# A change to a kernel

A Trainium2 kernel in raw Bass. Each change is traced through the code before it is run; then its result is given, and at the end why.

## The inputs

From the reference program:

~~~python
kernel_name = 'mk_gnn_ffn_d2_gnn_r32_44c3b0'
~~~

The reference program's inputs, by name, type and shape:

~~~text
x: float32 [3125, 256]
src: int32 [53125]
dst: int32 [53125]
edge_attr_64: float32 [53125, 64]
L0_gnn_Wq: float32 [256, 256]
L0_gnn_Wk: float32 [256, 256]
L0_gnn_Wv: float32 [256, 256]
L0_gnn_We: float32 [64, 8]
L0_gnn_Wo: float32 [256, 256]
L0_gnn_bo: float32 [256]
L0_ffn_W1: float32 [256, 1024]
L0_ffn_b1: float32 [1024]
L0_ffn_Wg: float32 [1024, 8]
L0_ffn_bg: float32 [8]
L0_ffn_Wd: float32 [8, 1024, 256]
L0_ffn_bd: float32 [8, 256]
L1_gnn_W1: float32 [256, 256]
L1_gnn_W2: float32 [256, 256]
L1_gnn_b: float32 [256]
L1_ffn_Wr: float32 [256, 8]
L1_ffn_br: float32 [8]
L1_ffn_ln_g: float32 [8, 256]
L1_ffn_ln_b: float32 [8, 256]
L1_ffn_W1: float32 [8, 256, 1024]
L1_ffn_b1: float32 [8, 1024]
L1_ffn_W2: float32 [8, 1024, 256]
L1_ffn_b2: float32 [8, 256]
~~~

## The kernel

This version passes the check below. Parts that the changes do not touch are left out, as marked.

~~~python
from contextlib import ExitStack
import concourse.bass as bass
from concourse import mybir
F32 = mybir.dt.float32
BF16 = mybir.dt.bfloat16
I32 = mybir.dt.int32
ALU = mybir.AluOpType
ACT = mybir.ActivationFunctionType
AX = mybir.AxisListType
N_NODES, D = 3125, 256
N_EDGES, ED = 53125, 64
H, DH = 8, 32
# ... lines 13 to 15 left out
G = 5
NG = T // G
E = 128
# ... lines 19 to 23 left out
GI = 4
NK = J // G
EITER = NK // GI
AHEAD = 2
R = 42
# ... lines 29 to 32 left out
S = 128
# ... lines 34 to 41 left out
class Order:
    def __init__(self, sem):
        self.sem, self.n, self.base = sem, 0, 0
    def link(self, eng, ins):
        ins.then_inc(self.sem, 1)
        self.n += 1
        eng.wait_ge(self.sem, self.base + self.n)
    def turn(self, i, per):
        self.base, self.start, self.per = i * per, self.n, per
    def leave(self, turns):
        assert self.n - self.start == self.per, (self.n - self.start, self.per)
        self.base, self.n = 0, self.start + turns * self.per
def build(nc, x, src, dst, edge_attr_64, L0_gnn_Wq, L0_gnn_Wk, L0_gnn_Wv, L0_gnn_We, L0_gnn_Wo, L0_gnn_bo,
# ... lines 55 to 57 left out
    def sb(ctx, name, shape, dt=F32):
        return ctx.enter_context(nc.sbuf_tensor(name, shape, dt))
    def sb_high(ctx, name, shape, dt=F32):
        return ctx.enter_context(nc.sbuf_tensor(name, shape, dt, side="right"))
    def ps(ctx, name, shape, dt=F32):
        return ctx.enter_context(nc.psum_tensor(name, shape, dt))
    def sem(name):
        return top.enter_context(nc.semaphore(name))
# ... lines 66 to 69 left out
    with top:
# ... lines 71 to 77 left out
        f_rows = dram("f_rows", [N_NODES, D])
# ... lines 79 to 88 left out
        before = sb(top, "before", [E, E])
        ones = sb(top, "ones", [128, 128])
        rank8 = sb(top, "rank8", [P, T, X])
        src_i = sb(top, "src_i", [E, J], I32)
        dst_i = sb(top, "dst_i", [E, J], I32)
        dst_f = sb(top, "dst_f", [E, J])
        same = sb(top, "same", [E, J])
# ... lines 96 to 117 left out
        dve_order = Order(sem("dve_order"))
        act_order = Order(sem("act_order"))
        pool_order = Order(sem("pool_order"))
        s_group = [sem(f"group{n}_gathered") for n in range(NG)]
        GATHER = 16 * G
        carrier = sem("carrier")
# ... lines 124 to 131 left out
        def normalise(v, src_tile, dst_tile):
            v.sem_inc(carrier, 1)
# ... lines 134 to 136 left out
            v.sem_inc(carrier, 1)
# ... lines 138 to 140 left out
            dve_order.link(v, nc.vector.tensor_scalar(variance[:], mean_var[:, :, 1], LN_EPS, None, ALU.add))
# ... lines 142 to 152 left out
        def fetch_turned(tT, psum):
            for b in range(3):
                n = min(4, G * KD - 4 * b)
                last = nc.scalar.activation(tT[:, 4 * b:4 * b + n, :].rearrange("p n c -> p (n c)"),
                                            psum[:, b, 0:n * P], ACT.Copy)
# ... lines 158 to 176 left out
        s_kst = sem("k_stored")
# ... lines 178 to 181 left out
        s_got = [sem(f"rows{g}_gathered") for g in range(GI)]
        qr_ctx = ExitStack()
        qr = sb_high(qr_ctx, "qr", [E, GI, G, D])
        with ExitStack() as st:
# ... lines 186 to 193 left out
            prev_i = sb(st, "prev_i", [E, 1], I32)
# ... lines 195 to 198 left out
            rank_g = sb(st, "rank_g", [NK, G * ET])
            base_f = sb(st, "base_f", [NK, G])
            base_g = sb(st, "base_g", [NK, G], I32)
            base_p = sb(st, "base_p", [NK, G])
            local_g = sb(st, "local_g", [NK, G * E], BF16)
            src_g = sb(st, "src_g", [NK, G * ET], I32)
            src_gf = sb(st, "src_gf", [NK, G * ET])
# ... lines 206 to 213 left out
            dst_hi = sb(st, "dst_hi", [E, J], I32)
# ... lines 215 to 227 left out
            pos_i = sb(st, "pos_i", [P, T], I32)
            psT = ps(st, "psT0", [128, 3, 512])
            psQ = ps(st, "psQ0", [128, 2, 512])
            psR = ps(st, "psR0", [128, 2, 512])
            psP = ps(st, "psP0", [128, 512])
# ... lines 233 to 237 left out
            def _(sp):
# ... lines 239 to 254 left out
                sp.dma_start(src_g[0:NK - 1, :], src[0:(NK - 1) * G * ET].rearrange("(k e) -> k e", k=NK - 1)).then_inc(s_src, 16)
                sp.dma_start(src_g[NK - 1:NK, 0:N_EDGES - (NK - 1) * G * ET],
                             src[(NK - 1) * G * ET:N_EDGES].rearrange("(k e) -> k e", k=1)).then_inc(s_src, 16)
                sp.dma_start(src_i[0:FULL, :], src[0:FULL * J].rearrange("(p j) -> p j", p=FULL)).then_inc(s_srcp, 16)
                sp.dma_start(src_i[FULL:FULL + 1, 0:REST], rest(src)).then_inc(s_srcp, 16)
# ... lines 260 to 262 left out
                sp.dma_start(rank_g[:], ranks[0:ET * J].rearrange("(k e) -> k e", k=NK)).then_inc(s_rankd, 16)
# ... lines 264 to 270 left out
                sp.dma_start(locals_[0:NK * G * E].rearrange("(k e) -> k e", k=NK), local_g[:]).then_inc(s_localst, 16)
                sp.dma_start(locals_[NK * G * E:(NK + 1) * G * E].rearrange("(k e) -> k e", k=1), local_g[NK - 1:NK, :])\
# ... lines 273 to 282 left out
            def _(pool):
# ... lines 284 to 311 left out
                for g in range(AHEAD):
                    for u in range(G):
                        nc.gpsimd.indirect_dma_start(out=qr[:, g, u, :], out_offset=None, in_=q_rows,
                                                     in_offset=bass.IndirectOffsetOnAxis(ap=src_t[:, g, u:u + 1], axis=0))\
                          .then_inc(s_got[g], 16)
                pool.wait_ge(s_pos, 1)
                for t in range(T):
                    if t % G == 0:
                        pool.wait_ge(s_klo, t // G + 1)
                    nc.gpsimd.indirect_dma_start(out=k_rows, out_offset=bass.IndirectOffsetOnAxis(ap=pos_i[:, t:t + 1], axis=0),
                                                 in_=k3[:, t].rearrange("p c d -> p (c d)"), in_offset=None).then_inc(s_kst, 16)
                pool.wait_ge(s_kst, 16 * T)
            @block.scalar
            def _(act):
# ... lines 326 to 340 left out
                def fetch_normed(i):
                    act.wait_ge(s_tr0, i + 1)
                    for b in range(3):
                        n = min(4, G * KD - 4 * b)
                        at = i * G * KD + 4 * b
                        last = nc.scalar.activation(nT[:, at:at + n, :].rearrange("p n c -> p (n c)"), psT[:, b, 0:n * P], ACT.Copy)
                    last.then_inc(s_t0, 1)
                def fetch_queries(i):
                    for t in range(i * G, (i + 1) * G):
                        act.wait_ge(s_q0, t + 1)
                        nc.scalar.activation(x0[:, t, :], psQ[0:P, t % 2, 0:D], ACT.Copy, scale=DH ** -0.5).then_inc(s_q0e, 1)
                def first_part(i):
                    if i >= 2:
                        act.wait_ge(s_krem, i - 1)
                    for u in range(G):
                        act.wait_ge(s_k0, i * G + u + 1)
                        nc.scalar.activation(k_f[:, i % 2, u, :], psQ[0:P, (i * G + u) % 2, 0:D], ACT.Copy)\
                          .then_inc(s_k0e, 1)
                    act.wait_ge(s_k0e, i * G + G + 2)
                    nc.scalar.activation(k3[:, i * G:(i + 1) * G, 0, :], k_f[:, i % 2], ACT.Copy).then_inc(s_khi, 1)
                def middle_part(i):
                    act.wait_ge(s_krem, i + 1)
                    nc.scalar.activation(k3[:, i * G:(i + 1) * G, 1, :], k_r[:, i % 2], ACT.Copy).then_inc(s_kmid, 1)
# ... lines 364 to 379 left out
            def _(pe):
# ... lines 381 to 426 left out
                for u in range(G):
                    last = nc.tensor.transpose(psP[0:ET, u * NK:(u + 1) * NK], src_gf[:, u * ET:(u + 1) * ET], ident[0:NK, 0:NK])
# ... lines 429 to 446 left out
            def _(v):
                link = lambda ins: dve_order.link(v, ins)
# ... lines 449 to 501 left out
                nc.vector.memset(src_g[64:NK, :], 0).then_inc(s_pad, 1)
                nc.vector.memset(src_i[96:E, :], 0).then_inc(s_pad, 1)
                nc.vector.memset(same[:, 0:1], 0.0)
# ... lines 505 to 511 left out
                link(nc.vector.tensor_tensor(same[:, 1:J], dst_f[:, 1:J], dst_f[:, 0:J - 1], ALU.is_equal))
                nc.vector.tensor_tensor(begins[:, 0:1], dst_f[:, 0:1], prev_f[:], ALU.not_equal)
                link(nc.vector.tensor_scalar(begins[:, 1:J], same[:, 1:J], -1.0, 1.0, ALU.mult, ALU.add))
# ... lines 515 to 541 left out
                nc.vector.tensor_tensor(by_tile(local_g)[:, :, 0:ET], by_tile(rank_g), base_p[:].unsqueeze(2).to_broadcast([NK, G, ET]),
# ... lines 543 to 546 left out
                nc.vector.tensor_copy(src_t[0:ET, 0:NK], psP[0:ET, 0:J].rearrange("p (u k) -> p k u", u=G)).then_inc(s_srck, 1)
# ... lines 548 to 570 left out
        with ExitStack() as st:
            we2 = sb(st, "we2", [2 * ED, 2 * H])
            src_s = sb(st, "src_s", [E, GI, G], I32)
# ... lines 574 to 589 left out
            psE = ps(st, "psE1", [128, 2, 512])
            psS = ps(st, "psS1", [128, 2, 512])
            psC = ps(st, "psC1", [128, 512])
            psK = ps(st, "psK1", [128, 3, 512])
# ... lines 594 to 610 left out
            def _(sp):
# ... lines 612 to 614 left out
                def load_ea(i, g, tail):
                    at = bass.ds((i * GI * G + g * G) * ED, G * ED)
# ... lines 617 to 623 left out
                def load_locals(i, g):
                    sp.wait_ge(s_kt, i * GI + g + 2)
                    sp.wait_ge(s_kta, i * GI + g + 2)
                    sp.dma_start(loc[:, (g + 1) % GI, :], locals_[bass.ds((i * GI + g + 1) * G * E, G * E)]
                                 .partition_broadcast(3 * R)).then_inc(s_loc[(g + 1) % GI], 16)
                last_i, last_g = REST // G // GI, REST // G % GI
                with sp.Fori(0, last_i) as i:
# ... lines 631 to 636 left out
                with sp.Fori(last_i + 1, EITER) as i:
# ... lines 638 to 648 left out
            def _(pool):
                def gather(n, g):
                    pool.wait_ge(s_staged, n + g - AHEAD + 1)
                    pool.sem_inc(s_open, 1)
                    for u in range(G):
                        nc.gpsimd.indirect_dma_start(
                            out=qr[:, g, u, :], out_offset=None, in_=q_rows,
                            in_offset=bass.IndirectOffsetOnAxis(ap=src_s[:, g, u:u + 1], axis=0)).then_inc(s_got[g], 16)
                for g in range(AHEAD, GI):
                    gather(0, g)
                with pool.Fori(1, EITER) as i:
                    for g in range(GI):
                        gather(i * GI, g)
                for s in sems0:
                    pool.sem_clear(s)
            @block.scalar
            def _(act):
# ... lines 666 to 670 left out
                def stage(at, g):
                    nc.scalar.activation(src_s[:, g, :], src_t[:, at, :].rearrange("p a u -> p (a u)"), ACT.Copy)\
                      .then_inc(s_staged, 1)
                def k_onehots(slot, k_slot, turn):
                    act.wait_ge(s_loc[slot], 16 * (turn + 1))
                    act.wait_ge(s_kta, turn * GI + slot + GI)
                    act.sem_inc(carrier, 1)
# ... lines 678 to 680 left out
                    act.wait_ge(s_kabs, turn * GI + slot + 1)
                    act.sem_inc(carrier, 1)
# ... lines 683 to 689 left out
                with act.Fori(0, EITER) as i:
                    for g in range(GI):
                        act.wait_ge(s_free, i * GI + g + AHEAD + 1)
                        act.sem_inc(carrier, 1)
                        stage(bass.ds(i * GI + g + AHEAD, 1), (g + AHEAD) % GI)
                        act.wait_ge(s_ead, i * GI + g + 1 + GI)
                        nc.scalar.activation(eaT[:, g, 0:2 * E], psE[:, g % 2, 0:2 * E], ACT.Copy)
                        nc.scalar.activation(eaT[0:ED, g, 2 * E:3 * E], psE[0:ED, g % 2, 2 * E:3 * E], ACT.Copy)\
# ... lines 698 to 700 left out
                        act.sem_inc(carrier, 1)
                        nc.scalar.activation(score[:, :, bass.ds(i * GI * G + g * G, G)].rearrange("p h u -> p u h"),
                                             psS[:, g % 2, 0:G * H].rearrange("p (u h) -> p u h", h=H), ACT.Copy)\
                          .then_inc(s_esk, 1)
                for h in range(H):
                    act.wait_ge(s_dT, h + 1)
                    for c, (a, b) in enumerate(CHUNKS):
                        if b - a < CH:
                            nc.scalar.activation(turned[0:CH, h, 0:c, :].rearrange("t c q -> t (c q)"),
                                                 psK[0:CH, h % 3, 0:c * ET], ACT.Copy)
                            last = nc.scalar.activation(turned[0:b - a, h, c, :], psK[0:b - a, h % 3, c * ET:(c + 1) * ET], ACT.Copy)
                    last.then_inc(s_dk, 1)
            @block.tensor
            def _(pe):
# ... lines 715 to 719 left out
                with pe.Fori(0, EITER) as i:
                    for g in range(GI):
                        _, first = nc.values_load_multi_w_load_instructions(
                            base_i[0:1, bass.ds(i * GI * G + g * G, G)], engines=[mybir.EngineType.PE], min_val=0, max_val=KB - CB)
# ... lines 724 to 734 left out
                        for m, (a, b) in enumerate(BANKS):
                            pe.wait_ge(s_kfree, (i * GI + g) * 3 + m + 1)
                            for u in range(a, b):
                                for c in range(CB):
                                    last = nc.tensor.matmul(psK[:, m, (u - a) * D:(u - a + 1) * D],
                                                            oh_k[:, K_SLOT[g], c, u * E:(u + 1) * E],
                                                            kp[:, bass.ds(first[u] + c, 1), :].rearrange("p a d -> p (a d)"),
# ... lines 742 to 758 left out
                pe.wait_ge(s_free, GI + NK)
# ... lines 760 to 766 left out
            def _(v):
                def k_onehots(slot, k_slot, turn):
                    v.wait_ge(s_loc[slot], 16 * (turn + 1))
# ... lines 770 to 778 left out
                dve_order.link(v, last)
                for n in range(2):
                    dve_order.link(v, nc.vector.tensor_scalar(k_at[:], rank_p[:] if n == 0 else k_at[:], part_of[:, n:n + 1], None, ALU.add))
                dve_order.link(v, nc.vector.tensor_copy(src_f[:], src_i[:]))
                dve_order.link(v, nc.vector.tensor_scalar(lo[:], src_f[:], -float(P // 2), 1.0 / P, ALU.add, ALU.mult))
                dve_order.link(v, nc.vector.tensor_scalar(hi[:], lo[:], MAGIC, None, ALU.add))
                dve_order.link(v, nc.vector.tensor_scalar(hi[:], hi[:], MAGIC, None, ALU.subtract))
                dve_order.link(v, nc.vector.scalar_tensor_tensor(lo[:], hi[:], -float(P), src_f[:], ALU.mult, ALU.add))
                dve_order.link(v, nc.vector.tensor_scalar(k_neg[:], k_at[:], -1.0, None, ALU.mult))
# ... lines 788 to 790 left out
                with v.Fori(0, EITER) as i:
                    for g in range(GI):
                        at = bass.ds(i * GI * G + g * G, G)
# ... lines 794 to 806 left out
                        v.sem_inc(carrier, 1)
# ... lines 808 to 810 left out
                dve_order.link(v, nc.vector.tensor_copy(counts[:, 0, :], psC[0:P, 0:T]))
                dve_order.link(v, nc.vector.tensor_scalar(counts[0:1, 0, 0:1], counts[0:1, 0, 0:1], -float(PADS), None, ALU.add))
# ... lines 813 to 819 left out
        s_next, s_rows, s_cont = sem("next_loaded"), sem("heads_tails"), sem("carry_on_made")
        s_rowsT, s_lr, s_lrT = (sem(n) for n in ("rows_turned", "reach_made", "reach_turned"))
        s_dotz = sem("dots_zeroed")
# ... lines 823 to 825 left out
        s_wv, s_v0, s_v0e = sem("v_w_loaded"), sem("v0_done"), sem("v0_fetched")
        s_dot, s_xback, s_targets, s_m, s_ex, s_sums, s_sumst, s_over = (sem(n) for n in (
            "dots_loaded", "x_back", "targets_ready", "shifted", "exp_done", "sums_ready", "sums_stored", "over_done"))
        with ExitStack() as st:
            fmax = sb(st, "fmax", [E, H, J])
            rmax = sb(st, "rmax", [E, H, J])
            sums = sb(st, "sums", [E, J, H])
            next_i = sb(st, "next_i", [E, 1], I32)
# ... lines 834 to 846 left out
            psV = ps(st, "psV2", [128, 2, 512])
            psR = ps(st, "psR2", [128, 512])
            psL = ps(st, "psL2", [128, 512])
            psO = ps(st, "psO2", [128, 512])
# ... lines 851 to 853 left out
            def _(sp):
                sp.wait_ge(s_dotz, 1)
                for a, b in ((0, 112), (112, ET)):
                    sp.dma_start(dot[a:b], dot_rows.rearrange("h (p j) -> p h j", p=ET)[a:b]).then_inc(s_dot, 16)
                sp.wait_ge(s_next, 1)
                sp.dma_start(next_i[0:FULL - 1, :], dst[0:FULL * J].rearrange("(p j) -> p j", p=FULL)[1:FULL, 0:1],
                             allow_slow_non_contiguous=True).then_inc(s_next, 16)
                sp.dma_start(next_i[FULL - 1:FULL, :], dst[FULL * J:FULL * J + 1].rearrange("(p j) -> p j", p=1),
                             allow_slow_non_contiguous=True).then_inc(s_next, 16)
                sp.wait_ge(s_dot, 32)
                for a, b in HALVES:
                    sp.dma_start(x_sb[a:b], rows_of_tiles(x)[a:b]).then_inc(s_xback, 16)
                sp.dma_start(bo[:], L0_gnn_bo.partition_broadcast(P)).then_inc(s_xback, 16)
                sp.wait_ge(s_sums, 1)
                sp.dma_start(expsum_rows.rearrange("(p j) h -> p (j h)", p=E), sums[:].rearrange("p j h -> p (j h)")).then_inc(s_sumst, 16)
                sp.wait_ge(s_sumst, 16)
            @block.gpsimd
            def _(pool):
                nc.gpsimd.iota(carry_on[:], pattern=[[P, T], [1, P]], base=0, channel_multiplier=0,
                               allow_small_or_imprecise_dtypes=True).then_inc(s_targets, 1)
                for s in sems1:
                    pool.sem_clear(s)
                pool.wait_ge(s_sumst, 16)
                for t in range(G):
                    nc.gpsimd.indirect_dma_start(out=den[:, t, :], out_offset=None, in_=expsum_rows,
                                                 in_offset=bass.IndirectOffsetOnAxis(ap=end_i[:, t:t + 1], axis=0))\
                      .then_inc(s_group[0], 16)
            @block.scalar
            def _(act):
                act.dma_start(w_v[:], L0_gnn_Wv.rearrange("(k p) d -> p k d", p=128)).then_inc(s_wv, 16)
                act.sem_inc(s_v0e, 2)
                for t in range(T):
                    act.wait_ge(s_v0, t + 1)
                    nc.scalar.activation(v_sb[:, t, :], psV[0:P, t % 2, 0:D], ACT.Copy).then_inc(s_v0e, 1)
                for h in range(H):
                    act.wait_ge(s_m, h + 1)
                    nc.scalar.activation(fmax[:, h, :], rmax[:, h, :], ACT.Exp).then_inc(s_ex, 1)
            @block.tensor
            def _(pe):
                pe.wait_ge(s_wv, 16)
                for t in range(T):
                    pe.wait_ge(s_v0e, t + 1)
                    for k in range(KD):
                        last = nc.tensor.matmul(psV[0:P, t % 2, 0:D], nT[:, t * KD + k, :], w_v[:, k, :],
                                                start=(k == 0), stop=(k == KD - 1))
                    last.then_inc(s_v0, 1)
                pe.wait_ge(s_rows, 1)
                for n in range(4):
                    last = nc.tensor.transpose(psR[0:H, n * E:(n + 1) * E], cols[:, n, :], ident[:])
                last.then_inc(s_rowsT, 1)
                pe.wait_ge(s_lr, 1)
                for n in range(2):
                    last = nc.tensor.transpose(psL[:, n * H:(n + 1) * H], ext[:, 2 + n, :], ident[0:H, 0:H])
                last.then_inc(s_lrT, 1)
                pe.wait_ge(s_sums, 1)
                pe.wait_ge(s_cont, 1)
                for t in range(T):
                    last = nc.tensor.matmul(psO[0:P, t * H:(t + 1) * H], carry_on[:, t, :], sums[:, J - 1, :],
                                            start=True, stop=True)
                last.then_inc(s_over, 1)
            @block.vector
            def _(v):
                link = lambda ins: dve_order.link(v, ins)
# ... lines 917 to 921 left out
                nc.vector.tensor_scalar(apart[:, 0:J], same[:], -1.0, BIG, ALU.add, ALU.mult)
# ... lines 923 to 968 left out
                for h in range(H):
                    v.wait_ge(s_ex, h + 1)
                    last = nc.vector.tensor_tensor_scan(sums[:, :, h], same[:], fmax[:, h, :], 0.0, ALU.mult, ALU.add)
# ... lines 972 to 978 left out
        s_w3, s_agg, s_trA, s_tA, s_trB, s_tB, s_o3, s_n3, s_kept3, s_h3, s_ge3, s_lg3, s_lg3e = (sem(n) for n in (
            "w3_loaded", "agg_ready", "agg_turned", "aggT_ready", "n3_turned", "n3T_ready", "o3_done", "n3_ready", "n3_kept",
            "h3_done", "gelu3_done", "logits3_done", "logits3_kept"))
        s_lgT, s_res, s_fold = sem("logits_turned"), sem("residual_ready"), sem("fold_made")
        s_tok = [sem(f"tokens{n}_stored") for n in range(2)]
        HALF = (313, 312)
        with ExitStack() as st:
# ... lines 986 to 995 left out
            psT = ps(st, "psT3", [128, 3, 512])
            psO = ps(st, "psO3", [128, 3 * 512])
            psH = ps(st, "psH3", [128, 2, 512])
            block = st.enter_context(nc.Block())
            @block.sync
            def _(sp):
                sp.dma_start(wo[:], L0_gnn_Wo.rearrange("(k p) d -> p k d", p=128)).then_inc(s_w3, 16)
                sp.dma_start(w1[:], L0_ffn_W1.rearrange("(k p) d -> p k d", p=128)).then_inc(s_w3, 16)
                sp.dma_start(wg[:], L0_ffn_Wg.rearrange("(k p) d -> p k d", p=128)).then_inc(s_w3, 16)
                sp.dma_start(gate_b[:], L0_ffn_bg.partition_broadcast(P)).then_inc(s_w3, 16)
                with sp.Fori(0, NG) as i:
                    sp.wait_ge(s_kept3, i + 1)
                    for a, b in HALVES:
                        sp.dma_start(rows_of_tiles(tok0)[a:b, bass.ds(i * G, G), :], n_sb[a:b, bass.ds(i * G, G), :])\
                          .then_inc(s_tok[0], 16)
                sp.wait_ge(s_w3, 64)
            @block.gpsimd
            def _(pool):
                for t in range(G, T):
                    nc.gpsimd.indirect_dma_start(out=den[:, t, :], out_offset=None, in_=expsum_rows,
                                                 in_offset=bass.IndirectOffsetOnAxis(ap=end_i[:, t:t + 1], axis=0))\
                      .then_inc(s_group[t // G], 16)
            @block.vector
            def _(v):
                def weights(i):
                    tiles = slice(i * G, (i + 1) * G)
                    link = lambda ins: dve_order.link(v, ins)
# ... lines 1023 to 1029 left out
                def weigh(i):
                    tiles = bass.ds(i * G, G)
# ... lines 1032 to 1035 left out
                def update(i):
                    tiles = bass.ds(i * G, G)
                    v.wait_ge(s_o3, i + 1)
                    dve_order.link(v, nc.vector.tensor_tensor(x_sb[:, tiles, :], x_sb[:, tiles, :],
# ... lines 1040 to 1042 left out
                    dve_order.link(v, normalise(v, lambda u: x_sb[:, bass.ds(i * G + u, 1), :].rearrange("p a d -> p (a d)"),
# ... lines 1044 to 1048 left out
                dve_order.link(v, nc.vector.tensor_tensor(fold[:], ident[:, 0:X], ident[:, 32:32 + X], ALU.add))
                dve_order.link(v, nc.vector.tensor_tensor(fold[:], fold[:], ident[:, 64:64 + X], ALU.add))
# ... lines 1051 to 1060 left out
                with v.Fori(1, NG - 1) as i:
                    dve_order.turn(i - 1, update_links)
                    update(i)
                    weigh(i + 1)
                dve_order.leave(NG - 2)
# ... lines 1066 to 1068 left out
            def _(act):
# ... lines 1070 to 1072 left out
                def gelus(i):
                    act.wait_ge(s_trB, i + 2)
                    for u in range(G):
                        for k in range(KD):
                            n = u * KD + k
                            last = nc.scalar.activation(nT[:, k, u * P:(u + 1) * P],
                                                        psT[:, n // 4, (n % 4) * P:(n % 4 + 1) * P], ACT.Copy)
# ... lines 1080 to 1085 left out
                def keep_logits(i):
                    for f in range(2):
                        act.wait_ge(s_lg3, i * 2 + f + 1)
                        act.sem_inc(carrier, 1)
                        nc.scalar.activation(logitsT[:, bass.ds(i * G * P + f * HALF[0], HALF[f])], psH[:, f, 0:HALF[f]], ACT.Copy)\
# ... lines 1091 to 1093 left out
                with act.Fori(0, NG - 1) as i:
# ... lines 1095 to 1100 left out
                nc.scalar.activation(logits[:].rearrange("p t e -> p (t e)"), psO[0:P, 0:T * X], ACT.Copy)
            @block.tensor
            def _(pe):
# ... lines 1104 to 1139 left out
                with pe.Fori(0, NG - 1) as i:
# ... lines 1141 to 1151 left out
        def route(name, picks, n_blocks):
            s_pick, s_cum, s_onehot, s_map, s_iota = (sem(name + n) for n in (
                "_picked", "_counted", "_one_hots", "_mapped", "_iota"))
            with ExitStack() as st:
# ... lines 1156 to 1159 left out
                both = sb(st, name + "both", [P, T, X])
# ... lines 1161 to 1168 left out
                slot_i = sb(st, name + "slot_i", [P, picks, T], I32)
                blk_i = sb(st, name + "blk_i", [P, picks, T], I32)
# ... lines 1171 to 1183 left out
                psM = ps(st, name + "psM", [128, 512])
                b_of = sb(st, name + "b_of", [1, n_blocks, X])
                be_f = sb(st, name + "be_f", [1, n_blocks])
                psN = ps(st, name + "psN", [128, 512])
                block = st.enter_context(nc.Block())
                @block.gpsimd
                def _(pool):
                    nc.gpsimd.iota(step[:], pattern=[[0, X], [S, T]], base=0, channel_multiplier=0,
                                   allow_small_or_imprecise_dtypes=True).then_inc(s_iota, 1)
                    nc.gpsimd.iota(b_of[:], pattern=[[1, n_blocks], [0, X]], base=0, channel_multiplier=0,
                                   allow_small_or_imprecise_dtypes=True).then_inc(s_iota, 1)
                    for row, n in ((row_s, S), (row_b, n_blocks)):
                        nc.gpsimd.iota(row[:], pattern=[[1, n]], base=0, channel_multiplier=0,
                                       allow_small_or_imprecise_dtypes=True).then_inc(s_iota, 1)
                    nc.gpsimd.iota(t_num[:], pattern=[[T, picks], [1, T]], base=0, channel_multiplier=0,
                                   allow_small_or_imprecise_dtypes=True).then_inc(s_iota, 1)
                    nc.gpsimd.iota(spare[:], pattern=[[0, n_blocks // 2], [S, 2]], base=1 + picks * N_NODES, channel_multiplier=1,
                                   allow_small_or_imprecise_dtypes=True).then_inc(s_iota, 1)
                @block.scalar
                def _(act):
                    act.wait_ge(s_pick, 1)
                    nc.scalar.activation(prob[:], work[:], ACT.Exp).then_inc(s_pick, 1)
                @block.tensor
                def _(pe):
                    pe.wait_ge(s_pick, 3)
                    nc.tensor.matmul(psN[0:P, 0:T * X], before[0:P, 0:P], both[:].rearrange("p t e -> p (t e)"), start=True, stop=True)
                    nc.tensor.matmul(psN[0:P, T * X:2 * T * X], ones[0:P, 0:P], both[:].rearrange("p t e -> p (t e)"),
                                     start=True, stop=True).then_inc(s_cum, 1)
                    for k in range(picks):
                        pe.wait_ge(s_onehot, k + 1)
                        for t in range(T):
                            last = nc.tensor.matmul(psM[0:S, 0:2 * n_blocks], in_slot[:, k, t, :],
                                                    named[:, k, t].rearrange("p a b -> p (a b)"),
                                                    start=(k == 0 and t == 0), stop=(k == picks - 1 and t == T - 1))
                    last.then_inc(s_map, 1)
                @block.vector
                def _(v):
                    link = lambda ins: dve_order.link(v, ins)
# ... lines 1222 to 1294 left out
        def experts(name, n_blocks, tok, s_tok, y, W1, W2, b2, own_w1):
            s_w1c, s_x0 = sem(name + "_common_w1"), [sem(f"{name}_rows{n}") for n in range(2)]
            s_w1 = [sem(f"{name}_w1_{n}_loaded") for n in range(2)] if own_w1 else None
            s_w2 = [sem(f"{name}_w2_{n}_loaded") for n in range(2)]
            s_tr, s_xT, s_h, s_ge, s_y, s_ye = (sem(name + n) for n in (
                "_turned", "_xT_ready", "_hidden", "_gelu", "_y_done", "_y_ready"))
            s_yst = [sem(f"{name}_y{n}_stored") for n in range(2)]
            turns = n_blocks // 2
            assert n_blocks == 2 * turns
            with ExitStack() as st:
# ... lines 1305 to 1308 left out
                from_s = [sb(st, f"{name}from_{n}", [S, 1], I32) for n in range(2)]
                to_s = [sb(st, f"{name}to_{n}", [S, 1], I32) for n in range(2)]
# ... lines 1311 to 1314 left out
                psT = ps(st, name + "psT", [128, 2, 512])
                psH = [ps(st, f"{name}psH{n}", [128, C]) for n in range(2)]
                psY = ps(st, name + "psY", [128, 2, 512])
                exp_flat = exp_par[:].rearrange("p e c -> p (e c)")
                npar = KC + 2 * KD
                s_from = sem(name + "_tokens_named")
                block = st.enter_context(nc.Block())
                @block.sync
                def _(sp):
# ... lines 1324 to 1327 left out
                    def load_w1(b, s, at):
                        if own_w1:
                            e = expert_of(at)
                            sp.wait_ge(s_h, b * 2 + 2)
                            sp.dma_start(w1[s][:], W1[bass.ds(e, 1)].rearrange("a (k p) c -> p (a k) c", p=128))\
                              .then_inc(s_w1[s], 16)
                    def load_w2(b, s, at):
                        e = expert_of(at)
                        sp.wait_ge(s_ye, b + 1)
                        sp.dma_start(w2[s][:], W2[bass.ds(e, 1)].rearrange("a (k p) c -> p (a k) c", p=128)).then_inc(s_w2[s], 16)
                        sp.dma_start(b2r[s][:], b2[bass.ds(e, 1), :].to_broadcast([S, D])).then_inc(s_w2[s], 16)
                    load_w1(0, 0, slice(0, 1))
                    with sp.Fori(0, turns - 1) as t:
                        load_w1(t * 2 + 1, 1, bass.ds(t * 2 + 1, 1))
                        load_w2(t * 2, 0, bass.ds(t * 2, 1))
                        load_w1(t * 2 + 2, 0, bass.ds(t * 2 + 2, 1))
                        load_w2(t * 2 + 1, 1, bass.ds(t * 2 + 1, 1))
# ... lines 1345 to 1348 left out
                def _(pool):
                    def load_rows(t, s):
# ... lines 1351 to 1353 left out
                        pool.sem_inc(carrier, 1)
                        nc.gpsimd.indirect_dma_start(out=xr[s][:], out_offset=None, in_=tok,
                                                     in_offset=bass.IndirectOffsetOnAxis(ap=from_s[s][:, 0:1], axis=0))\
                          .then_inc(s_x0[s], 16)
                    def store_rows(t, s):
                        b = t * 2 + s
                        pool.wait_ge(s_ye, b + 3)
                        pool.sem_inc(carrier, 1)
                        nc.gpsimd.indirect_dma_start(out=y, out_offset=bass.IndirectOffsetOnAxis(ap=to_s[s][:, 0:1], axis=0),
                                                     in_=yr[s][:], in_offset=None).then_inc(s_yst[s], 16)
# ... lines 1364 to 1366 left out
                    with pool.Fori(0, turns - 2) as t:
# ... lines 1368 to 1377 left out
                def _(act):
                    act.sem_inc(s_ge, 2)
                    with act.Fori(0, turns) as t:
                        for s in range(2):
                            for m in range(KC):
                                if m % (KC // 2) == 0:
                                    act.wait_ge(s_h, (t * 2 + s) * 2 + 5 + m // (KC // 2))
                                last = nc.scalar.activation(hT[s][:, m, :], psH[s][:, m * 128:(m + 1) * 128], ACT.Gelu,
                                                            bias=par[s][:, m:m + 1] if own_w1 else b1_0[:, m:m + 1])
                            last.then_inc(s_ge, 1)
                @block.tensor
                def _(pe):
                    def turn(t, s):
                        pe.wait_ge(s_x0[s], (t + 1) * 16)
                        for k in range(KD):
                            last = nc.tensor.transpose(psT[:, s, k * 128:(k + 1) * 128], xr[s][:, k * 128:(k + 1) * 128], ident[:])
                        last.then_inc(s_tr, 1)
# ... lines 1395 to 1418 left out
                    turn(0, 0)
                    turn(0, 1)
# ... lines 1421 to 1423 left out
                    with pe.Fori(0, turns - 1) as t:
                        hidden(t, 1)
                        turn(t + 1, 0)
                        output(t, 0)
                        hidden(t + 1, 0)
                        turn(t + 1, 1)
# ... lines 1430 to 1434 left out
                def _(v):
                    def fetch_rows(t, s, order):
                        b = t * 2 + s
                        if own_w1:
                            e = v.value_load(block_e[0:1, order], min_val=0, max_val=X - 1)
                            v.wait_ge(s_ge, b + 1)
                            v.sem_inc(carrier, 1)
                            dve_order.link(v, nc.vector.tensor_copy(par[s][:], exp_flat[:, bass.ds(e * npar, npar)]))
# ... lines 1443 to 1451 left out
                    def fetch_output(t, s, order, slot_used=True):
# ... lines 1453 to 1455 left out
                        v.sem_inc(carrier, 1)
                        dve_order.link(v, nc.vector.tensor_copy(to_s[s][:], to_i[:, order]))
# ... lines 1458 to 1471 left out
                    with v.Fori(1, turns - 1) as t:
                        dve_order.turn(t - 1, 4 if own_w1 else 2)
                        for s in range(2):
                            fetch_rows(t + 1, s, bass.ds(t * 2 + s + 2, 1))
                            name_tokens(s, bass.ds(t * 2 + s + 4, 1))
                            fetch_output(t, s, bass.ds(t * 2 + s, 1))
                    dve_order.leave(turns - 2)
# ... lines 1479 to 1482 left out
        s_yt = [sem(f"outputs{n}_loaded") for n in range(NG)]
        s_n6, s_f6, s_f6st = sem("n6_ready"), sem("f6_ready"), sem("f6_stored")
        with ExitStack() as st:
# ... lines 1486 to 1492 left out
            def _(v):
                link = lambda ins: dve_order.link(v, ins)
# ... lines 1495 to 1498 left out
                                                              ALU.mult, ALU.add)
                    link(last)
                    for t in range(i * G, (i + 1) * G):
                        last = nc.vector.bn_stats(stats6[:, t, :], x_sb[:, t, :])
                    link(last)
                    for t in range(i * G, (i + 1) * G):
                        last = nc.vector.bn_aggr(mv6[:, t, :], stats6[:, t, :])
                    link(last)
                link(nc.vector.tensor_scalar(sq6[:], mv6[:, :, 1], LN_EPS, None, ALU.add))
                inverse_root(v, inv_dev6[:], sq6[:], root_t[:])
                for i in range(NG):
                    for t in range(i * G, (i + 1) * G):
                        last = nc.vector.tensor_scalar(n_sb[:, t, :], x_sb[:, t, :], mv6[:, t, 0:1], inv_dev6[:, t:t + 1],
                                                       ALU.subtract, ALU.mult)
                    last.then_inc(s_n6, 1)
                v.wait_ge(s_n6, NG)
            @block.scalar
            def _(act):
                for i in range(NG):
                    act.wait_ge(s_n6, i + 1)
                    for t in range(i * G, (i + 1) * G):
                        last = nc.scalar.activation(yt[:, t, :], n_sb[:, t, :], ACT.Copy, scale=rsq_deg[:, t:t + 1])
                    last.then_inc(s_f6, 1)
            @block.sync
            def _(sp):
                for i in range(NG):
                    tiles = slice(i * G, (i + 1) * G)
                    for a, b in HALVES:
                        sp.dma_start(yt[a:b, tiles, :], rows_of_tiles(y0[1:1 + N_NODES])[a:b, tiles, :]).then_inc(s_yt[i], 16)
                with sp.Fori(0, NG) as i:
                    sp.wait_ge(s_f6, i + 1)
                    for a, b in HALVES:
# ... lines 1531 to 1594 stand in the diff
        s_w8, s_b8, s_bd, s_g8, s_tr8, s_t8, s_e8, s_ef, s_n8, s_tr8n, s_t8n, s_lg8, s_lg8e = (sem(n) for n in (
            "w8_loaded", "bias8_loaded", "joined8", "g8_ready", "sums8_turned", "sums8T_ready", "e8_done",
            "e8_fetched", "n8_ready", "n8_turned", "n8T_ready", "logits8_done", "logits8_kept"))
        s_br, s_own, s_inv = sem("router_bias_loaded"), sem("own_norm_done"), sem("own_deviations_ready")
        with ExitStack() as st:
            wg1 = sb(st, "wg1", [128, KD, D])
            wg2 = sb(st, "wg2", [128, KD, D])
            wr = sb(st, "wr", [128, KD, X])
            bn = sb(st, "bn", [P, D])
            gr_rows = sb(st, "gr", [E, T, D])
            gr = gr_rows[0:P]
            tile_s = sb(st, "tile_s", [P, G, D])
            tile_q = sb(st, "tile_q", [P, G, D])
            tN = sb(st, "tN8", [128, G * KD, P])
            stats8 = sb(st, "stats8", [P, T, 6])
            emb_mv = sb(st, "emb_mv", [P, T, 2])
            x_mv = sb(st, "x_mv", [P, T, 2])
            sq = sb(st, "sq", [P, T])
            inv_len = sb(st, "inv_len", [P, T])
            inv_dev = sb(st, "inv_dev", [P, T])
            inv_own = sb(st, "inv_own", [P, T])
            tS = sb(st, "tS8", [128, G * KD, P])
            tQ = sb(st, "tQ8", [128, G * KD, P])
            psT = ps(st, "psT8", [128, 3, 512])
            psO = ps(st, "psO8", [128, 3 * 512])
            psG = ps(st, "psG8", [128, 512])
            block = st.enter_context(nc.Block())
            @block.sync
            def _(sp):
                sp.dma_start(wg1[:], L1_gnn_W1.rearrange("(k p) d -> p k d", p=128)).then_inc(s_w8, 16)
                sp.dma_start(wg2[:], L1_gnn_W2.rearrange("(k p) d -> p k d", p=128)).then_inc(s_w8, 16)
                sp.dma_start(wr[:], L1_ffn_Wr.rearrange("(k p) d -> p k d", p=128)).then_inc(s_w8, 16)
                sp.dma_start(bn[:], L1_gnn_b.partition_broadcast(P)).then_inc(s_b8, 16)
                sp.dma_start(gate_b[:], L1_ffn_br.partition_broadcast(P)).then_inc(s_br, 16)
                sp.wait_ge(s_w8, 48)
                sp.wait_ge(s_b8, 16)
                sp.wait_ge(s_br, 16)
                for i in range(NG):
                    if i <= NG // 2:
                        sp.wait_ge(s_own, i + 1)
                    else:
                        sp.wait_ge(s_inv, i - NG // 2 + 1)
                    for a, b in HALVES:
                        sp.dma_start(rows_of_tiles(tok1)[a:b, i * G:(i + 1) * G, :], n_sb[a:b, i * G:(i + 1) * G, :])\
                          .then_inc(s_tok[1], 16)
            @block.gpsimd
            def _(pool):
                for t in range(T):
                    nc.gpsimd.indirect_dma_start(out=gr_rows[:, t, :], out_offset=None, in_=run_rows,
                                                 in_offset=bass.IndirectOffsetOnAxis(ap=end_i[:, t:t + 1], axis=0))\
                      .then_inc(s_group[t // G], 16)
            @block.vector
            def _(v):
                link = lambda ins: dve_order.link(v, ins)
# ... lines 1649 to 1745 left out
            def _(act):
# ... lines 1747 to 1750 left out
                def own_norm(i):
                    act.wait_ge(s_n8, i + 1)
                    act.wait_ge(s_inv, 1)
                    for t in range(i * G, (i + 1) * G):
                        last = nc.scalar.activation(n_sb[:, t, :], gr[:, t, :], ACT.Copy, scale=inv_own[:, t:t + 1])
                    last.then_inc(s_own, 1)
                def keep_logits(i):
# ... lines 1758 to 1760 left out
                    nc.scalar.activation(logits[:, i * G:(i + 1) * G, :].rearrange("p u e -> p (u e)"), psG[0:P, 0:G * X], ACT.Copy)\
                      .then_inc(s_lg8e, 1)
                with act.Fori(0, NG) as i:
# ... lines 1764 to 1771 left out
            def _(pe):
# ... lines 1773 to 1796 left out
                for i in range(NG):
                    pe.wait_ge(s_ef, i + 1)
                    for u in range(G):
                        last = nc.tensor.matmul(psO[0:P, u * D:(u + 1) * D],
                                                carry_on[:, i * G + u, :], acc[:, GI - 1, G - 1, :], start=True, stop=True)
# ... lines 1802 to 1806 left out
                with pe.Fori(1, NG - 1) as i:
# ... lines 1808 to 1815 left out
        s_o11, s_out = sem("o11_ready"), sem("out_stored")
        with ExitStack() as st:
# ... lines 1818 to 1820 left out
            def _(v):
                for i in range(NG):
                    v.wait_ge(s_yt[i], 32 + 64)
                    for k in range(2):
                        for t in range(i * G, (i + 1) * G):
                            last = nc.vector.scalar_tensor_tensor(x_sb[:, t, :], yt[:, k, t, :], gate[:, k, t:t + 1], x_sb[:, t, :],
                                                                  ALU.mult, ALU.add)
                        if k == 0:
                            dve_order.link(v, last)
                    last.then_inc(s_o11, 1)
            @block.sync
            def _(sp):
                for i in range(NG):
                    tiles = slice(i * G, (i + 1) * G)
                    for k in range(2):
                        for a, b in HALVES:
                            sp.dma_start(yt[a:b, k, tiles, :], rows_of_tiles(y1[1 + k * N_NODES:1 + (k + 1) * N_NODES])[a:b, tiles, :])\
                              .then_inc(s_yt[i], 16)
                with sp.Fori(0, NG) as i:
                    sp.wait_ge(s_o11, i + 1)
                    for a, b in HALVES:
                        sp.dma_start(rows_of_tiles(out)[a:b, bass.ds(i * G, G), :], x_sb[a:b, bass.ds(i * G, G), :]).then_inc(s_out, 16)
                sp.wait_ge(s_out, 32 * NG)
# ... lines 1844 to 1861 left out
~~~

## The check

Each version is built for the chip and then run in the instruction-level simulator with its race detector on. The run must end, and the outputs must be finite and agree with the reference within bounds. A version can fail by a data race, a semaphore race, a deadlock, NaN or inf, wrong values, a read of memory that it has not written, or a refusal by the build. The simulator fills memory that was never written with NaN and refuses most reads of bytes that still belong to an earlier tile. The race detector takes semaphore waits and drains, with what follows from them, as order. Queue order serves between TensorE's matmuls and transposes, except in the row-tile case below; on another engine it does not order a compute instruction's write after an earlier compute instruction's read, whatever the distance. It also counts as data races, when nothing orders them, two engines on one PSUM bank and 32-partition quadrant, reads included; two matmuls from different row tiles of one tiling mode into one bank and quadrant; and two Pool instructions in which different Q7 cores both read or both write the same 16 partitions, the cores being counted from each operand's start partition. A wait on an engine's compute instruction covers its earlier compute instructions. Most reads of SBUF or PSUM bytes last written under another tensor's name are refused, padding included.

## Change 1, to the kernel above

~~~diff
--- before.py
+++ after.py
@@ -1531,64 +1531,59 @@
                         sp.dma_start(rows_of_tiles(f_rows)[a:b, bass.ds(i * G, G), :], yt[a:b, bass.ds(i * G, G), :])\
                           .then_inc(s_f6st, 16)
                 sp.wait_ge(s_f6st, 32 * NG)
-        s_st7, s_free7, s_acc, s_accst, s_accfree = (sem(n) for n in (
-            "indices7_staged", "rows7_free", "sums7_ready", "sums7_stored", "sums7_free"))
+        s_free7, s_acc, s_kept7, s_accst, s_accfree = (sem(n) for n in (
+            "rows7_free", "sums7_ready", "sums7_kept", "sums7_stored", "sums7_free"))
         s_got7 = [sem(f"rows7_{g}_gathered") for g in range(GI)]
         acc_ctx = ExitStack()
         acc = sb(acc_ctx, "acc7", [E, GI, G, D])
         with ExitStack() as st:
-            src_s = sb(st, "src_s7", [E, GI, G], I32)
             fr = sb(st, "fr", [E, GI, G, D])
+            psA = ps(st, "psA7", [128, 2, 3 * 512])
             block = st.enter_context(nc.Block())
+            def sums(n, u):
+                return psA[:, n % 2, u * D:(u + 1) * D]
+            @block.gpsimd
+            def _(pool):
+                for n in range(NK):
+                    if n >= GI:
+                        pool.wait_ge(s_free7, n - GI + 1)
+                    for u in range(G):
+                        nc.gpsimd.indirect_dma_start(out=fr[:, n % GI, u, :], out_offset=None, in_=f_rows,
+                                                     in_offset=bass.IndirectOffsetOnAxis(ap=src_i[:, n * G + u:n * G + u + 1], axis=0))\
+                          .then_inc(s_got7[n % GI], 16)
+            @block.vector
+            def _(v):
+                dve_order.link(v, nc.vector.memset(sums(GI - 1, G - 1), 0.0))
+                with v.Fori(0, EITER) as i:
+                    dve_order.turn(i, GI * G)
+                    for g in range(GI):
+                        v.wait_ge(s_got7[g], (i + 1) * G * 16)
+                        v.wait_ge(s_kept7, i * GI + g + 1)
+                        for u in range(G):
+                            prev = sums(g, u - 1) if u else sums(g + 1, G - 1)
+                            dve_order.link(v, nc.vector.scalar_tensor_tensor(
+                                sums(g, u), prev, same[:, bass.ds(i * GI * G + g * G + u, 1)], fr[:, g, u, :], ALU.mult, ALU.add))
+                            if u == 0:
+                                v.sem_inc(s_acc, 1)
+                        v.sem_inc(s_free7, 1)
+                dve_order.leave(EITER)
+                v.sem_inc(s_acc, 1)
             @block.scalar
             def _(act):
+                act.sem_inc(s_kept7, 2)
                 with act.Fori(0, EITER) as i:
                     for g in range(GI):
-                        act.wait_ge(s_free7, i * GI + g + 1)
-                        act.sem_inc(carrier, 1)
-                        nc.scalar.activation(src_s[:, g, :], src_i[:, bass.ds(i * GI * G + g * G, G)], ACT.Copy).then_inc(s_st7, 1)
-            @block.gpsimd
-            def _(pool):
-                with pool.Fori(0, EITER) as i:
-                    for g in range(GI):
-                        pool.wait_ge(s_st7, i * GI + g + 1)
-                        pool.sem_inc(carrier, 1)
-                        for u in range(G):
-                            nc.gpsimd.indirect_dma_start(out=fr[:, g, u, :], out_offset=None, in_=f_rows,
-                                                         in_offset=bass.IndirectOffsetOnAxis(ap=src_s[:, g, u:u + 1], axis=0))\
-                              .then_inc(s_got7[g], 16)
-            @block.vector
-            def _(v):
-                dve_order.link(v, nc.vector.memset(acc[:, GI - 1, G - 1, :], 0.0))
-                v.sem_inc(s_free7, GI)
-                v.sem_inc(s_acc, 1)
-                with v.Fori(0, EITER) as i:
-                    dve_order.turn(i, GI * (G - 1))
-                    for g in range(GI):
-                        v.wait_ge(s_got7[g], (i + 1) * G * 16)
-                        v.wait_ge(s_accfree, i * GI + g + 1)
-                        if g:
-                            v.wait_ge(s_acc, i * GI + g)
-                        else:
-                            v.wait_ge(s_acc, i * GI + 1)
-                        for u in range(G):
-                            n = g * G + u - 1
-                            ins = nc.vector.scalar_tensor_tensor(acc[:, g, u, :], acc[:, n // G % GI, n % G, :],
-                                                                 same[:, bass.ds(i * GI * G + g * G + u, 1)], fr[:, g, u, :],
-                                                                 ALU.mult, ALU.add)
-                            if u < G - 1:
-                                dve_order.link(v, ins)
-                        ins.then_inc(s_acc, 1)
-                        v.wait_ge(s_acc, i * GI + g + 2)
-                        v.sem_inc(s_free7, 1)
-                dve_order.leave(EITER)
+                        act.wait_ge(s_accfree, i * GI + g + 1)
+                        act.wait_ge(s_acc, i * GI + g + 2)
+                        nc.scalar.activation(acc[:, g].rearrange("p u d -> p (u d)"), psA[:, g % 2, 0:G * D], ACT.Copy)\
+                          .then_inc(s_kept7, 1)
             @block.sync
             def _(sp):
                 sp.sem_inc(s_accfree, GI)
                 to = run_rows.rearrange("(p j) d -> p j d", p=E)
                 with sp.Fori(0, EITER) as i:
                     for g in range(GI):
-                        sp.wait_ge(s_acc, i * GI + g + 2)
+                        sp.wait_ge(s_kept7, i * GI + g + 3)
                         sp.dma_start(to[:, bass.ds(i * GI * G + g * G, G), :], acc[:, g]).then_inc(s_accst, 16)
                         sp.wait_ge(s_accst, (i * GI + g + 1) * 16)
                         sp.sem_inc(s_accfree, 1)
~~~

### Trace

1. Hunks, in order.
 - Semaphores: `s_st7` goes and `s_kept7` comes, so the group still holds five.
 - Tiles: `src_s7` goes. `psA7` [128, 2, 1536] fp32 comes. `sums(n, u)` names columns u*256 to u*256+255 of half n%2.
 - Pool: the Fori over staged indices becomes a Python loop over NK groups that reads `src_i` directly, waiting on `s_free7` from n = GI.
 - Vector: the memset and the running sums move from `acc` to `psA`. Each of the G steps is linked. `s_acc` rises after u = 0 and once after the loop. The wait on `s_accfree` leaves Vector and `s_kept7` replaces it.
 - Scalar: index staging goes. It now copies each half of `psA` into `acc[:, g]` and raises `s_kept7`.
 - Sync: the store waits on `s_kept7 >= n+3` instead of `s_acc >= n+2`.

2. Sizes. The J = 420 columns follow from 53125 edges over 127 rows: FULL = 126, REST = 205. So NK = 84, GI = 4, EITER = 21, G = 5. `psA` takes 2*1536*4 = 12288 B, six banks of eight. Half 0 is banks 0-2 and half 1 is banks 3-5. Steps u = 0,1 lie in a half's first bank, 2,3 in its second, 4 in its third, so no step straddles a bank. The phases before and after hold eight banks of their own (2+2+1+3 and 3+3+2), so no PSUM tensor can be living at top level. SBUF shrinks by 80 B.

3. Operand legality. `scalar_tensor_tensor` has `prev` in PSUM, `fr` in SBUF, scalar `same[:, ds]` in SBUF and an fp32 PSUM output. The Trainium skill's PSUM page allows Vector one tensor input from PSUM and 4-byte writes, and pointer scalars do not count. Both SBUF operands start at partition 0. The Scalar copy reads 1280 contiguous columns over three banks. The skill's page on advanced details says trn2 allows several PSUM banks in one instruction, and 1280 is under ScalarE's 4K limit. The output `acc[:, g]` has 5*256 = 1280 contiguous elements, so the shapes match.

4. Which half does a group use? `sums(g, u)` uses g%2 while the group number is n = 4i+g. Since 4 is even, g%2 = n%2. The `prev` for u = 0 is `sums(g+1, 4)`, the other half, hence group n-1's last step. For n = 0 it is half 1, step 4, and the memset wrote `sums(3, 4)`, half 1, step 4: the same bytes, linked first. For g = 0 at i = 1, `prev` is half 1, written by group 3. Correct.

5. Does the link count agree? `turn(i, 20)` and five links in each of four groups give 20. The waits are i*20 + start + k; `leave(21)` asserts 20 and sets n = start + 420. The memset's link comes before `start` is taken. The count agrees.

6. `s_acc`: group m's u = 0 is linked, so the write and the read of the tail are complete before the sequencer's increment to m+1. Scalar for group n waits n+2, which is group n+1's u = 0. For n = 0 that is 2. For n = 40 it is 42, given by group 41. For n = 83 it is 85: 84 in the loop plus the one after `leave`, which follows the last link. All five steps of group n precede that increment, so the data is complete.

7. Can Scalar and Vector share a bank? Scalar copying group n reads half n%2 after group n+1's u = 0 has finished. Vector then runs group n+1's u = 1..4, reading and writing only half (n+1)%2. Group n+2's first step writes half n%2 and waits `s_kept7 >= n+3`. That semaphore starts at 2 and reaches n+3 on completion of the copy of group n. The same step reads half (n+1)%2, whose copy waits for `s_acc >= n+3`, raised only after this step. Groups 0 and 1 wait 1 and 2, both met by the initial 2; no copy has read those halves yet. Every cross-engine pair on a bank is ordered, both ways.

8. Is there a cycle? Vector's group n+2 needs copy n; copy n needs group n+1's u = 0 and `s_accfree >= n+1`. `s_accfree` starts at 4, and store n-4 raises it to n+1. Store n-4 needs `s_kept7 >= n-1`, which copy n-4 supplies. For n = 4, 5 is reached after store 0. Each dependency points backwards; the last copy's extra increment comes from Vector unconditionally. None found.

9. `acc` slots: Scalar overwrites slot n%4 only after the SP has waited `s_accst >= (n-3)*16`, the full count through store n-4. The store at n waits n+3, the completion of copy n. `s_accst` has one store in flight. Ordered.

10. Gather slots: Pool's group n waits `s_free7 >= n-3`, raised after group n-4's fifth link, hence after all reads of that `fr` slot. Vector waits `s_got7[g] >= (i+1)*80`. The next five gathers on that semaphore begin only after this wait passed and the slot was freed, so no later increment can fill the count. The first four groups wait for nothing, and `fr` is new there. The last target is 21*80 = 1680, met by 21 gatherings of five.

11. Indices: the removed staging was a Copy from int32 to int32. `src_i[:, c:c+1]` for c = 0..419 carries the same values in [128,1] form, like `end_i[:, t:t+1]`. `src_i` lives in `top` and nothing in this block writes it. Its rows 96 to 127 have the zero memset as well as the loads, and the former code read the same whole columns. Row 127 therefore fetches a valid row.

12. Removed waits: `s_st7` ordered staging and, through Scalar's wait on `s_free7`, the reuse of the `fr` slots, which Pool's own wait on `s_free7` now orders. The `s_accfree` wait moved with the writer of `acc`. The `s_acc` wait between groups is replaced by the link on u = 4. The old `sem_inc(s_free7, GI)` is replaced by the unguarded first four groups. Scalar's `carrier` increment leaves with a dynamic-address copy and Pool's with its Fori; the new Scalar copy has static addresses, like the `eaT` copy after `s_ead`. Vector's dynamic scalar directly after waits has the form it had before.

13. Semaphore ownership: `s_acc` and `s_free7` rise only on Vector, `s_kept7` only on Scalar (2 first, then completions), `s_accfree` only on SP. No wait has two rival sources.

14. Coverage: the copy reads columns 0..1279 of a half, all written under `psA7`; columns 1280..1535 are never read. The later `acc[:, GI-1, G-1, :]` is written by the copy of group 83, slot 3. The lines that use it print no dependence on the removed memset.

15. Weighing: no fault follows. The riskiest access is Vector's u = 0 read of the previous half's third bank beside Scalar's copy of that half. It is closed by `act.wait_ge(s_acc, i * GI + g + 2)` with the increment after the link, and in the other direction by `v.wait_ge(s_kept7, i * GI + g + 1)`. The forecast is a pass, with some doubt left for builder limits on the 420 unrolled gathers.

Verdict before the run: it passes the check (chance of passing: 88 in 100).

### Result

The version passed the check. It also gave the right result on a Trainium2 chip.

## Why change 1 passed

A near version failed with a data race:

~~~text
PsumBankConflict: PSUM bank conflict (core 0): DVE READ(psA7) and the earlier Activation READ(psA7) both use PSUM bank 2, partitions 0-31, and nothing orders them: the earlier instruction is Activation instruction #1194 and engine DVE is only synchronized with Activation instructions through #1193.
Prior Instruction I-6982 : ACT Activation wait:S[sums7_ready]>=R[Activation_tmp_6979] out=[dt.float32@acc7_set:[[5120, 128], [1, 1280]]] in=[dt.float32@psA7_set:[[3072, 128], [1, 1280]], 0, 1, 0] func=ActivationFunctionType.Copy  update:S[sums7_kept]++1
[cut]
~~~

From that version to this one (the hunks that bear on the fault; 2 others are left out):

~~~diff
--- before.py
+++ after.py
@@ -1554,20 +1554,19 @@
             @block.vector
             def _(v):
-                nc.vector.memset(sums(GI - 1, G - 1), 0.0).then_inc(s_acc, 1)
+                dve_order.link(v, nc.vector.memset(sums(GI - 1, G - 1), 0.0))
                 with v.Fori(0, EITER) as i:
-                    dve_order.turn(i, GI * (G - 1))
+                    dve_order.turn(i, GI * G)
                     for g in range(GI):
                         v.wait_ge(s_got7[g], (i + 1) * G * 16)
                         v.wait_ge(s_kept7, i * GI + g + 1)
-                        v.wait_ge(s_acc, i * GI + g + 1)
                         for u in range(G):
                             prev = sums(g, u - 1) if u else sums(g + 1, G - 1)
-                            ins = nc.vector.scalar_tensor_tensor(sums(g, u), prev, same[:, bass.ds(i * GI * G + g * G + u, 1)],
-                                                                 fr[:, g, u, :], ALU.mult, ALU.add)
-                            if u < G - 1:
-                                dve_order.link(v, ins)
-                        ins.then_inc(s_acc, 1)
+                            dve_order.link(v, nc.vector.scalar_tensor_tensor(
+                                sums(g, u), prev, same[:, bass.ds(i * GI * G + g * G + u, 1)], fr[:, g, u, :], ALU.mult, ALU.add))
+                            if u == 0:
+                                v.sem_inc(s_acc, 1)
+                        v.sem_inc(s_free7, 1)
                 dve_order.leave(EITER)
-                v.wait_ge(s_acc, NK + 1)
+                v.sem_inc(s_acc, 1)
             @block.scalar
             def _(act):
~~~

The weak point is the hand-over between groups. Step u = 0 of group n+1 takes `prev` from the last sum of group n, columns 1024 to 1279 of that half, in its third bank. Scalar's copy of group n reads all 1280 columns of the same half.

In the near version, `ins.then_inc(s_acc, 1)` stood on the last step of each group. `s_acc` therefore reached n+2 when group n ended, and the copy and Vector's next u = 0 could run together. The message shows this: a DVE read of `psA7` against Activation's 1280-column read from offset 0, in bank 2, half 0's third. The message does not print the DVE instruction, but only the u = 0 step reads a half's third bank: the steps u = 1 to 4 read the sums of u = 0 to 3, in the first two.

Here each step is linked and `v.sem_inc(s_acc, 1)` comes after u = 0. The copy's wait for n+2 is met only once group n+1's first step has completed. The last copy gets its 85 from the increment after `leave`. In the other direction, `v.wait_ge(s_kept7, i * GI + g + 1)` holds group n+2 until copy n is complete. `s_acc` no longer marks the end of a group, so Pool waits on `s_free7`.

The rule is that two engines may not use one bank and quadrant unordered, reads included. The check and message state it, and the Trainium skill's PSUM page reports read-with-read collisions on trn2. The near version on a chip is not run.

The trace in hindsight. The forecast was right. Steps 6 and 7 decided it, and step 15 named the very pair of reads that the near version's message reports.

Step 2 is false in "The phases before and after hold eight banks": both quoted sums, 2+2+1+3 and 3+3+2, belong to phases printed before this one. The phase printed after it, with `psT8`, `psO8` and `psG8`, holds 3+3+1 = 7. The space conclusion stands. The same step's J = 420 and 127 rows rest on constants in left-out lines.

The pass settles for this version the doubt about the 420 unrolled gathers, and the run on the chip gave the right result.

To carry over. When a running sum moves into PSUM and another engine copies it out, check the first step of the next group, which still reads the old half. The copy's semaphore must rise after that step, or that step must wait for the copy, because two reads of one bank and quadrant conflict too.
